# A change to a kernel

A Trainium2 kernel in raw Bass. Each change is traced through the code before it is run; then its result is given, and at the end why.

## The inputs

From the reference program:

~~~python
kernel_name = 'mk_gnn_preln_d1_gnn_r32_8086b9'
_drawn_inputs = setup_inputs
def setup_inputs(seed: int=0):
    np.random.seed(seed)
    _w = jnp.asarray
    def _rec_inputs():
        import jax
        import jax.numpy as jnp
        _gk = jax.random.key(seed)
        x = -0.000202 + 1 * jax.random.normal(jax.random.fold_in(_gk, 1), (50000, 128), jnp.float32)
        src = jax.random.randint(jax.random.fold_in(_gk, 2), (50000,), 0, 50000, jnp.int32)
        dst = jax.random.randint(jax.random.fold_in(_gk, 3), (50000,), 0, 50000, jnp.int32)
        _o = jnp.argsort(dst, stable=True)
        src = src[_o]
        dst = dst[_o]
        edge_attr_64 = 0.000155561 + 1.00019 * jax.random.normal(jax.random.fold_in(_gk, 11), (50000, 64), jnp.float32)
        return (x, src, dst, edge_attr_64)
    x, src, dst, edge_attr_64 = _rec_inputs()
    def _L0_gnn_setup():
        import jax, jax.numpy as jnp
        import numpy as np
        N_NODES, N_EDGES = (50000, 18750)
        NODE_DIM, EDGE_DIM = (128, 64)
        H, HD = (4, 32)
        key = jax.random.key(seed)
        k = jax.random.split(key, 6)
        node_features = jax.random.normal(k[0], (N_NODES, NODE_DIM), jnp.float32)
        edge_indices = jax.random.randint(k[1], (2, N_EDGES), 0, N_NODES, jnp.int32)
        edge_features = jax.random.normal(k[2], (N_EDGES, EDGE_DIM), jnp.float32)
        W_node = jax.random.normal(k[3], (H * HD, NODE_DIM), jnp.float32) / np.sqrt(NODE_DIM).astype(np.float32)
        W_edge = jax.random.normal(k[4], (H * HD, EDGE_DIM), jnp.float32) / np.sqrt(EDGE_DIM).astype(np.float32)
        a = jax.random.normal(k[5], (H, 3 * HD), jnp.float32)
        return {'node_features': node_features, 'edge_indices': edge_indices, 'edge_features': edge_features, 'W_node': W_node, 'W_edge': W_edge, 'a': a}
    _L0_gnn_all = _L0_gnn_setup()
    _L0_gnn_in = {k: v for k, v in _L0_gnn_all.items() if k in ('W_node', 'W_edge', 'a')}
    del _L0_gnn_all
    return {'x': x, 'src': src, 'dst': dst, 'edge_attr_64': edge_attr_64, 'L0_gnn_W_node': _L0_gnn_in['W_node'], 'L0_gnn_W_edge': _L0_gnn_in['W_edge'], 'L0_gnn_a': _L0_gnn_in['a']}
def setup_inputs(seed=0):
    import zlib
    import numpy as np
    out = dict(_drawn_inputs(seed))
    spreads = {}
    factors = {}
    for name, (base, spread) in spreads.items():
        noise = np.random.default_rng([zlib.crc32(name.encode()), seed]).standard_normal(out[name].shape)
        drawn = base * np.exp(spread * noise) if base else spread * noise
        out[name] = jnp.asarray(drawn.astype(out[name].dtype))
    for name, factor in factors.items():
        out[name] = (out[name] * factor).astype(out[name].dtype)
    return out
~~~

## The kernel

This version passes the check below. Parts that the changes do not touch are left out, as marked.

~~~python
import itertools
import numpy as np
import concourse.bass as bass
from concourse import mybir
from contextlib import ExitStack
LOOP = 15
class Step:
    def __init__(self, turn, at):
        self.turn, self.at = turn, at
    def __add__(self, n):
        return Step(self.turn, self.at + n)
    def value(self, scale=1, plus=0):
        const = scale * self.at + plus
        return const if self.turn is None else self.turn * (LOOP * scale) + const
    def turns(self, ring, scale=1, plus=0):
        const = scale * (self.at // ring) + plus
        return const if self.turn is None else self.turn * (LOOP // ring * scale) + const
def general_path(nc, x, src, dst, edge, out, flag, w_h, w_tgt, w_edge, ident, ones, ring, banks):
    f32, i32 = mybir.dt.float32, mybir.dt.int32
    ALU, ACT, AX = mybir.AluOpType, mybir.ActivationFunctionType, mybir.AxisListType
    N, D = x.shape
    E, K = edge.shape
    H = w_tgt.shape[1]
    HD = D // H
    HC = D + H
    EPS = 1e-5
    NEWTON = 3
    GT = 125
    TILES = E // GT
    assert TILES * GT == E and N == E
    node_table = nc.dram_tensor("node_table_scratch", (N, HC + H), f32, kind="Internal").ap()
    max_table = nc.dram_tensor("max_table_scratch", (N, H), f32, kind="Internal").ap()
    sum_table = nc.dram_tensor("sum_table_scratch", (N, H + 1), f32, kind="Internal").ap()
    edge_scratch = nc.dram_tensor("edge_scratch", (E, K), f32, kind="Internal").ap()
    ctx = ExitStack()
    with ctx:
        used = 0
        def tile(width):
            nonlocal used
            used += width
            return ring[0:GT, used - width:used]
        def sem(name):
            return ctx.enter_context(nc.semaphore(name))
        rows, centred, squares, relu, relu_T = tile(D), tile(D), tile(D), tile(D), ring[0:D, 4 * D:4 * D + GT]
        used += D
        total, mean, square_sum, variance, rstd, root = (tile(1) for _ in range(6))
# ... lines 47 to 52 left out
        z_a, z_b, att, positive, tile_max, old_max, new_max = (tile(H) for _ in range(7))
# ... lines 54 to 72 left out
        def applies(engine):
            return engine.If(engine.value_load(flag[0:1, 0:1], min_val=0, max_val=1) < 1)
# ... lines 75 to 118 left out
            def gather(tile, table, ids, gathered):
                gp.indirect_dma_start(out=tile, out_offset=None, in_=table,
                                      in_offset=bass.IndirectOffsetOnAxis(ap=ids, axis=0)).then_inc(gathered, 16)
            def scatter(table, tile, ids, written):
                gp.indirect_dma_start(out=table, out_offset=bass.IndirectOffsetOnAxis(ap=ids, axis=0), in_=tile,
                                      in_offset=None).then_inc(written, 16)
# ... lines 125 to 154 left out
            def same_destination(t, steps, k):
                nc.vector.tensor_copy(dst_f, dst_id).then_inc(steps, 1)
                nc.vector.tensor_copy(dst_fs, dst_ids).then_inc(steps, 1)
                dve.wait_ge(steps, k(2))
                nc.vector.tensor_scalar(equal, dst_fs, dst_f, None, ALU.is_equal).then_inc(steps, 1)
# ... lines 160 to 264 left out
        def _(pe):
            with applies(pe):
# ... lines 267 to 272 left out
                with pe.Fori(0, TILES) as t:
# ... lines 274 to 277 left out
                    pe.wait_ge(spread_ready, t + 1)
                    nc.tensor.matmul(p_a[0:GT, 0:H * GT], ones[0:GT, 0:GT], spread, start=True, stop=True).then_inc(spread_done, 1)
                with pe.Fori(0, TILES) as t:
                    pe.wait_ge(b_exp, t + 1)
                    nc.tensor.matmul(p_a[0:GT, 0:H + 1], equal, ex, start=True, stop=True).then_inc(b_summed, 1)
                with pe.Fori(0, TILES) as t:
                    pe.wait_ge(c_message, t + 1)
                    nc.tensor.matmul(p_a[0:GT, 0:D], equal, message, start=True, stop=True).then_inc(c_summed, 1)
def gat_layer(nc, x, src, dst, edge, w_node, w_edge, att, out):
    f32, i32, bf16 = mybir.dt.float32, mybir.dt.int32, mybir.dt.bfloat16
    ALU, ACT, AX = mybir.AluOpType, mybir.ActivationFunctionType, mybir.AxisListType
    N, D = x.shape
    E, K = edge.shape
    H = att.shape[0]
    HD = D // H
    EPS = 1e-5
    NEWTON = 3
    P = 128
    NT = 100
    UNITS = N // NT
    GU = 4
    STEPS = UNITS // GU
    GB = 5
    BU = GU * GB
    BATCHES = STEPS // GB
    UH = BU * H
    LONG = 3 * GB
    BR = LONG // GB
    SHORT = 5
    TURNED, MULTIPLIED, WEIGHED, SUMMED = 1, 2, 2 * GB, 2 * GB + 1
    COPIED, STORED = SUMMED + 1, SUMMED + 2
    AHEAD = 3
    HC = D + H
    UC, UP = 4, UNITS // 4
    BL = 125
    NB = E // BL
    BP, BC = 100, NB // 100
    assert UNITS * NT == N and STEPS * GU == UNITS and BATCHES * GB == STEPS and NB * BL == E
    assert UC * UP == UNITS and BP * BC == NB and 2 * K == P and D == P and N == E
    start_scratch = nc.dram_tensor("window_start_scratch", (UNITS,), i32, kind="Internal").ap()
    flag_scratch = nc.dram_tensor("same_as_before_scratch", (UNITS, H, P + 1), f32, kind="Internal").ap()
    rel_scratch = nc.dram_tensor("relative_node_scratch", (UNITS * P,), bf16, kind="Internal").ap()
    ctx = ExitStack()
    with ctx:
        def sb(name, shape, dt=f32):
            return ctx.enter_context(nc.sbuf_tensor(name, shape, dt))
        def pb(name, shape, dt=f32):
            return ctx.enter_context(nc.psum_tensor(name, shape, dt))
        def sem(name):
            return ctx.enter_context(nc.semaphore(name))
        ident = sb("ident", [P, P])
# ... lines 329 to 331 left out
        node_number = sb("node_number", [NT, 1])
# ... lines 333 to 337 left out
        w_h = sb("w_h", [D, HC])
        w_tgt = sb("w_tgt", [D, H])
        w_edge2 = sb("w_edge2", [P, 2, H])
# ... lines 341 to 352 left out
        hs = sb("hs", [P, BR, BU, HC])
        o = sb("o", [NT, GB, GU, D])
        mask = sb("mask", [P, SHORT, GU, NT])
        rel_row = sb("rel_row", [NT, GB, GU, P], bf16)
        maskT = sb("maskT", [NT, BR, BU, P], bf16)
        moments = sb("moments", [P, BR, BU, 2, 2, 3])
        wcol = sb("wcol", [P, BR, BU, H])
        rstd = sb("rstd", [P, BR, BU, 2])
# ... lines 361 to 386 left out
        ef = sb("ef", [P, GB, GU, K])
        efT = sb("efT", [P, SHORT, 2, P])
# ... lines 389 to 391 left out
        rsT = sb("rsT", [D, SHORT, GU, P])
        rnT = sb("rnT", [D, SHORT, GU, NT])
# ... lines 394 to 396 left out
        tgt = sb("tgt", [NT, BU, H])
# ... lines 398 to 400 left out
        z_src = sb("z_src", [P, BU, H])
        z_tgt = sb("z_tgt", [P, BU, H])
        z_a = sb("z_a", [P, BU, H])
# ... lines 404 to 419 left out
        wrow = sb("wrow", [UH, P])
        p_src = pb("p_src", [P, GU, P])
        p_node = pb("p_node", [P, 512])
        p_z = pb("p_z", [P, 512])
        p_misc = pb("p_misc", [P, 512])
        p_h = pb("p_h", [P, 2, 512])
        p_out = pb("p_out", [P, GU, D])
        p_att = pb("p_att", [P, 512])
        pn = p_node[:, 0:GU * NT].rearrange("p (u n) -> p u n", u=GU)
        pe_T = p_misc[:, 0:2 * P].rearrange("p (q e) -> p q e", q=2)
        ph = p_h[:, :, 0:2 * HC].rearrange("p b (u c) -> p b u c", u=2)
        p_edge = p_att[:, 0:BR * UH].rearrange("p (b u h) -> p b u h", b=BR, u=BU)
        p_tgt = p_att[0:NT, BR * UH:(BR + 1) * UH].rearrange("p (u h) -> p u h", u=BU)
        p_z3 = p_z[:, 0:3 * UH].rearrange("p (u k h) -> p u k h", u=BU, k=3)
        pz_T = p_z[0:UH, 3 * UH:3 * UH + P]
        pw_c = p_z[:, 3 * UH + P:4 * UH + P].rearrange("p (u h) -> p u h", u=BU)
# ... lines 436 to 449 left out
        edge_loaded = [sem(f"edge_loaded{i}") for i in range(GB)]
# ... lines 451 to 454 left out
        src_T, node_T, edge_T, maskT_ready = sem("src_T"), sem("node_T"), sem("edge_T"), sem("maskT_ready")
        src_T_sb, node_T_sb, edge_T_sb = sem("src_T_sb"), sem("node_T_sb"), sem("edge_T_sb")
        h_done, h_sb, tgt_done, edge_done = sem("h_done"), sem("h_sb"), sem("tgt_done"), sem("edge_done")
# ... lines 458 to 460 left out
        tgt_steps, tgt3_ready, z3_done = sem("tgt_steps"), sem("tgt3_ready"), sem("z3_done")
        z_steps, z_ready, z_T, flag_steps = sem("z_steps"), sem("z_ready"), sem("z_T"), sem("flag_steps")
        max_steps, mseg_ready, diff_ready = sem("max_steps"), sem("mseg_ready"), sem("diff_ready")
        em_ready, ex_ready = sem("em_ready"), sem("ex_ready")
        sum_steps, wrow_ready, w_T, w_col = sem("sum_steps"), sem("wrow_ready"), sem("w_T"), sem("w_col")
        held_steps, held_ready, held_summed, holds_ready = (sem("held_steps"), sem("held_ready"), sem("held_summed"),
                                                            sem("holds_ready"))
        windows = ExitStack()
        windows_path = windows.enter_context(nc.Block())
        def pipeline(engine, step):
            head, last = STORED + LONG - 1, STEPS + STORED
            turns = (STEPS - 1 - head) // LOOP
            for t in range(head):
                step(Step(None, t), t)
            with engine.Fori(0, turns) as turn:
                for t in range(head, head + LOOP):
                    step(Step(turn, t), t)
            for t in range(head + turns * LOOP, last):
                step(Step(None, t), t)
        def within(s, at_least=0):
            return s.turn is not None or at_least <= s.at < STEPS
        def wait(engine, semaphore, value):
            if not isinstance(value, int) or value > 0:
                engine.wait_ge(semaphore, value)
        def place(s):
            return (s.at // GB) % BR, slice(s.at % GB * GU, s.at % GB * GU + GU)
        @windows_path.sync
# ... lines 488 to 529 left out
            def step(t, at):
                for s in ([t + n for n in range(AHEAD)] if t.turn is None and at == 0 else []) + [t + AHEAD]:
                    if within(s):
                        load_rows(s)
                        load_nodes(s)
                        load_edges(s)
                        if s.at % GB == 0:
                            load_flags(s)
                s = t + -STORED
                if within(s):
                    sp.wait_ge(out_ready, s.value(1, 1))
                    sp.dma_start(out[bass.ds(s.value(GU * NT), GU * NT), :].rearrange("(u n) d -> n u d", u=GU),
                                 o[:, s.at % GB, :, :]).then_inc(out_stored[s.at % GB], 16)
# ... lines 543 to 577 left out
            def step(t, at):
                if t.turn is None and at == 0:
                    for k in range(3):
                        gather(t + k)
                if within(t + 3):
                    gather(t + 3)
            pipeline(gp, step)
        @windows_path.vector
        def _(dve):
# ... lines 587 to 653 left out
            def statistics(s, chain):
                b, us = place(s)
                dve.wait_ge(src_gathered[s.at % GB], s.turns(GB, 16 * GU, 16 * GU))
                flat = moments[:, b, :, :, :, :].rearrange("p u a c m -> p u a (c m)")
                for i, u in enumerate(range(us.start, us.stop)):
                    nc.vector.bn_stats(flat[:, u, 0, :], xs[:, s.at % GB, i, :]).then_inc(stats_raw, 1)
                    next(chain, None)
                dve.wait_ge(node_loaded[s.at % LONG], s.turns(LONG, 16, 16))
                for u in range(us.start, us.stop):
                    nc.vector.bn_stats(flat[0:NT, u, 1, :], xn[:, b, u, :]).then_inc(stats_raw, 1)
                    next(chain, None)
            def means(s):
                b, us = place(s)
                half = moments[:, b, us, :, :, :]
                wait(dve, node_relu, s.value(1, 1 - SHORT))
                dve.wait_ge(stats_raw, s.value(2 * GU, 2 * GU))
                nc.vector.scalar_tensor_tensor(negmean2[:, s.at % SHORT, :, :], half[:, :, :, 0, 1], -1.0, half[:, :, :, 1, 1],
                                               ALU.mult, ALU.subtract).then_inc(means_ready, 1)
            def masks(s):
                b, us = place(s)
                wait(dve, sums_done, s.value(1, 1 - SHORT))
                nc.vector.tensor_tensor(mask[:, s.at % SHORT, :, :], node_iota[:, :].unsqueeze(1).broadcast_to([P, GU, NT]),
                                        rel_col[:, bass.ds(s.value(GU), GU)].unsqueeze(2).broadcast_to([P, GU, NT]),
                                        ALU.is_equal).then_inc(mask_ready, 1)
            def row_masks(s):
                b, us = place(s)
                dve.wait_ge(rel_loaded[s.at % GB], s.turns(GB, 16, 16))
                wait(dve, z3_done, s.turns(GB, 1, 1 - BR))
                nc.vector.tensor_scalar(maskT[:, b, us, :], rel_row[:, s.at % GB, :, :], node_number[:, 0:1], None,
                                        ALU.is_equal).then_inc(maskT_ready, 1)
            def weigh(s):
                b, us = place(s)
                dve.wait_ge(w_col, s.turns(GB, 1, 1))
                wait(dve, sums_done, s.value(1, 1 - SHORT))
                nc.vector.tensor_tensor(v[:, s.at % SHORT, :, :].rearrange("p u (h j) -> p u h j", h=H),
                                        hs[:, b, us, 0:D].rearrange("p u (h j) -> p u h j", h=H),
                                        wcol[:, b, us, :].unsqueeze(3).broadcast_to([P, GU, H, HD]),
                                        ALU.mult).then_inc(v_ready, 1)
            def batch_of(s):
                return (s.at // GB) % BR, s.turns(GB)
            def variances(s):
                b, _ = batch_of(s)
                half = moments[:, b, :, :, :, :]
                k = lambda n: s.turns(GB, 4 + 3 * NEWTON, n)
                dve.wait_ge(means_ready, s.turns(GB, GB, GB))
                nc.vector.tensor_tensor(r4[:, :, :], half[:, :, :, 0, 1], half[:, :, :, 1, 1], ALU.subtract).then_inc(rstd_steps, 1)
                nc.vector.tensor_tensor(var4[:, :, :], half[:, :, :, 0, 2], half[:, :, :, 1, 2], ALU.add).then_inc(rstd_steps, 1)
                yield
                dve.wait_ge(rstd_steps, k(2))
                nc.vector.tensor_tensor(r4[:, :, :], r4[:, :, :], r4[:, :, :], ALU.mult).then_inc(rstd_steps, 1)
                nc.vector.tensor_scalar(var4[:, :, :], var4[:, :, :], 4.0 / D, 4.0 * EPS, ALU.mult, ALU.add).then_inc(rstd_steps, 1)
                yield
                dve.wait_ge(rstd_steps, k(4))
                nc.vector.tensor_tensor(var4[:, :, :], var4[:, :, :], r4[:, :, :], ALU.add).then_inc(var4_ready, 1)
                yield
                dve.wait_ge(var4_ready, s.turns(GB, 1, 1))
                nc.vector.tensor_scalar(rstd[:, b, :, :].bitcast(i32), var4[:, :, :].bitcast(i32), -0.5, float(0x5F3759DF),
                                        ALU.mult, ALU.add).then_inc(guess_ready, 1)
            def inverse_deviations(s):
                b, _ = batch_of(s)
                r = rstd[:, b, :, :]
                k = lambda n: s.turns(GB, 4 + 3 * NEWTON, n)
                dve.wait_ge(guess_ready, s.turns(GB, 1, 1))
                for i in range(NEWTON):
                    nc.vector.tensor_tensor(r4[:, :, :], r, r, ALU.mult).then_inc(rstd_steps, 1)
                    yield
                    dve.wait_ge(rstd_steps, k(5 + 3 * i))
                    nc.vector.scalar_tensor_tensor(r4[:, :, :], r4[:, :, :], -0.5, var4[:, :, :], ALU.mult, ALU.mult).then_inc(rstd_steps, 1)
                    yield
                    dve.wait_ge(rstd_steps, k(6 + 3 * i))
                    nc.vector.scalar_tensor_tensor(r, r4[:, :, :], 1.5, r, ALU.add, ALU.mult).then_inc(rstd_steps, 1)
                    yield
                    dve.wait_ge(rstd_steps, k(7 + 3 * i))
            def targets(s):
                b, _ = batch_of(s)
                dve.wait_ge(tgt_done, s.turns(GB, GB, GB))
                wait(dve, z3_done, s.turns(GB))
                k = lambda n: s.turns(GB, 5, n)
                nc.vector.tensor_tensor(tgt[:, :, :], p_tgt, rstd[0:NT, b, :, 1].unsqueeze(2).broadcast_to([NT, BU, H]),
                                        ALU.mult).then_inc(tgt_steps, 1)
                dve.wait_ge(h_sb, s.turns(GB, GB, GB))
                nc.vector.tensor_tensor(z_src[:, :, :], hs[:, b, :, D:HC], rstd[:, b, :, 0].unsqueeze(2).broadcast_to([P, BU, H]),
                                        ALU.mult).then_inc(z_steps, 1)
                yield
                dve.wait_ge(tgt_steps, k(1))
                nc.vector.tensor_copy(tgt3[:, :, 0, :], tgt[:, :, :]).then_inc(tgt_steps, 1)
                dve.wait_ge(edge_done, s.turns(GB, GB, GB))
                dve.wait_ge(z_steps, s.turns(GB, 4, 1))
                nc.vector.tensor_tensor(z_a[:, :, :], z_src[:, :, :], p_edge[:, b, :, :], ALU.add).then_inc(z_steps, 1)
                yield
                dve.wait_ge(tgt_steps, k(2))
                nc.vector.tensor_tensor(tgt_rest[:, :, :], tgt[:, :, :], tgt3[:, :, 0, :], ALU.subtract).then_inc(tgt_steps, 1)
                yield
                dve.wait_ge(tgt_steps, k(3))
                nc.vector.tensor_copy(tgt3[:, :, 1, :], tgt_rest[:, :, :]).then_inc(tgt_steps, 1)
                yield
                dve.wait_ge(tgt_steps, k(4))
                nc.vector.tensor_tensor(tgt_rest2[:, :, :], tgt_rest[:, :, :], tgt3[:, :, 1, :], ALU.subtract).then_inc(tgt_steps, 1)
                yield
                dve.wait_ge(tgt_steps, k(5))
                nc.vector.tensor_copy(tgt3[:, :, 2, :], tgt_rest2[:, :, :]).then_inc(tgt3_ready, 1)
            def attention(s):
                b, _ = batch_of(s)
                k = lambda n: s.turns(GB, 4, n)
                dve.wait_ge(z3_done, s.turns(GB, 1, 1))
                nc.vector.tensor_reduce(z_tgt[:, :, :], p_z3.rearrange("p u k h -> p u h k"), axis=AX.X, op=ALU.add).then_inc(z_steps, 1)
                yield
                dve.wait_ge(z_steps, k(3))
                nc.vector.tensor_tensor(z_b[:, :, :], z_a[:, :, :], z_tgt[:, :, :], ALU.add).then_inc(z_steps, 1)
                yield
                dve.wait_ge(z_steps, k(4))
                wait(dve, z_T, s.turns(GB))
                nc.vector.scalar_tensor_tensor(z_l[:, :, :], z_b[:, :, :], 0.2, z_b[:, :, :], ALU.mult, ALU.max).then_inc(z_ready, 1)
            def segments(s):
                b, _ = batch_of(s)
                dve.wait_ge(flags_loaded[b], s.turns(LONG, 16, 16))
                nc.vector.tensor_scalar(isend[:, :], flags[:, b, 1:P + 1], -1.0, 1.0, ALU.mult, ALU.add).then_inc(flag_steps, 1)
                nc.vector.tensor_tensor_scan(cfwd[:, :], flags[:, b, 0:P], ones[0:UH, :], 0.0, ALU.mult, ALU.add).then_inc(flag_steps, 1)
            def maxima(s):
                b, _ = batch_of(s)
                k = lambda n: s.turns(GB, 2, n)
                dve.wait_ge(z_T, s.turns(GB, 1, 1))
                nc.vector.tensor_tensor_scan(mfwd[:, :], flags[:, b, 0:P], pz_T, 0.0, ALU.mult, ALU.max).then_inc(max_steps, 1)
                yield
                dve.wait_ge(max_steps, k(1))
                dve.wait_ge(flag_steps, k(1))
                nc.vector.tensor_tensor(mend[:, :], mfwd[:, :], isend[:, :], ALU.mult).then_inc(max_steps, 1)
                yield
                dve.wait_ge(max_steps, k(2))
                wait(dve, em_ready, s.turns(GB))
                nc.vector.tensor_tensor_scan(mseg[:, ::-1], flags[:, b, 1:P + 1][:, ::-1], mend[:, ::-1], 0.0,
                                             ALU.mult, ALU.max).then_inc(mseg_ready, 1)
                yield
                dve.wait_ge(mseg_ready, s.turns(GB, 1, 1))
                wait(dve, ex_ready, s.turns(GB))
                nc.vector.tensor_tensor(diff[:, :], pz_T, mseg[:, :], ALU.subtract).then_inc(diff_ready, 1)
            def normalise(s):
                b, _ = batch_of(s)
                k = lambda n: s.turns(GB, 6, n)
                dve.wait_ge(ex_ready, s.turns(GB, 1, 1))
                nc.vector.tensor_tensor_scan(sfwd[:, :], flags[:, b, 0:P], ex[:, :], 0.0, ALU.mult, ALU.add).then_inc(sum_steps, 1)
                dve.wait_ge(em_ready, s.turns(GB, 1, 1))
                dve.wait_ge(flag_steps, s.turns(GB, 2, 2))
                nc.vector.scalar_tensor_tensor(rest[:, :], cfwd[:, :], float(E), em[:, :], ALU.subtract, ALU.mult).then_inc(sum_steps, 1)
                yield
                dve.wait_ge(sum_steps, k(2))
                nc.vector.tensor_tensor(den[:, :], sfwd[:, :], rest[:, :], ALU.subtract).then_inc(sum_steps, 1)
                yield
                dve.wait_ge(sum_steps, k(3))
                nc.vector.tensor_tensor(dend[:, :], den[:, :], isend[:, :], ALU.mult).then_inc(sum_steps, 1)
                yield
                dve.wait_ge(sum_steps, k(4))
                nc.vector.tensor_tensor_scan(dseg[:, ::-1], flags[:, b, 1:P + 1][:, ::-1], dend[:, ::-1], 0.0,
                                             ALU.mult, ALU.add).then_inc(sum_steps, 1)
                yield
                dve.wait_ge(sum_steps, k(5))
                nc.vector.reciprocal(rden[:, :], dseg[:, :]).then_inc(sum_steps, 1)
                yield
                dve.wait_ge(sum_steps, k(6))
                wait(dve, w_T, s.turns(GB))
                nc.vector.tensor_tensor(wrow[:, :], ex[:, :], rden[:, :], ALU.mult).then_inc(wrow_ready, 1)
            def weight_columns(s):
                b, _ = batch_of(s)
                dve.wait_ge(w_T, s.turns(GB, 1, 1))
                nc.vector.tensor_tensor(wcol[:, b, :, :], pw_c, rstd[:, b, :, 0].unsqueeze(2).broadcast_to([P, BU, H]),
                                        ALU.mult).then_inc(w_col, 1)
            def step(t, at):
                g = at % GB
                last_batch = t + -GB
                closing = at >= GB and within(last_batch + -g)
                ended = at >= 2 * GB and within(last_batch + -GB + -g)
                chain = iter(())
                if ended and g == 0:
                    weight_columns(last_batch + -GB)
                if closing and g != 1:
                    chain = (inverse_deviations, None, attention, maxima, normalise)[g](last_batch)
                if within(t):
                    statistics(t, chain)
                    means(t)
                    if g == 0 and at > 0 and within(t + GB):
                        nc.vector.tensor_copy(idx[:, (at // GB + 1) % BR, :],
                                              src_col[:, bass.ds(t.turns(GB, BU, BU), BU)]).then_inc(idx_ready, 1)
                    if g == GB - 1:
                        chain = itertools.chain(chain, variances(t))
                    if closing and g == 1:
                        chain = targets(last_batch)
                    next(chain, None)
                    row_masks(t)
                    next(chain, None)
                elif closing and g == 1:
                    chain = targets(last_batch)
                if closing and g == 1:
                    segments(last_batch)
                for _ in chain:
                    pass
                if within(t + -WEIGHED):
                    masks(t + -WEIGHED)
                    weigh(t + -WEIGHED)
            pipeline(dve, step)
        @windows_path.scalar
        def _(act):
            def relu_rows(s):
                b, us = place(s)
                act.wait_ge(means_ready, s.value(1, 1))
                wait(act, src_T, s.value(1, 1 - SHORT))
                for i, u in enumerate(range(us.start, us.stop)):
                    last = nc.scalar.activation(rs[:, s.at % SHORT, i, :], xs[:, s.at % GB, i, :], ACT.Relu, scale=2.0, bias=negmean2[:, s.at % SHORT, i, 0:1])
                last.then_inc(src_relu, 1)
                wait(act, node_T, s.value(1, 1 - SHORT))
                for i, u in enumerate(range(us.start, us.stop)):
                    last = nc.scalar.activation(rn[:, s.at % SHORT, i, :], xn[:, b, u, :], ACT.Relu, scale=2.0, bias=negmean2[0:NT, s.at % SHORT, i, 1:2])
                last.then_inc(node_relu, 1)
            def step(t, at):
                g = at % GB
                if at >= GB and within(t + -GB + -g) and g == 3:
                    act.wait_ge(mseg_ready, t.turns(GB))
                    wait(act, wrow_ready, t.turns(GB, 1, -1))
                    nc.scalar.activation(em[:, :], mseg[:, :], ACT.Exp, scale=-1.0).then_inc(em_ready, 1)
                    act.wait_ge(diff_ready, t.turns(GB))
                    nc.scalar.activation(ex[:, :], diff[:, :], ACT.Exp).then_inc(ex_ready, 1)
                if within(t):
                    relu_rows(t)
                s = t + -COPIED
                if within(s):
                    act.wait_ge(sums_done, s.value(1, 1))
                    wait(act, out_stored[s.at % GB], s.turns(GB, 16))
                    nc.scalar.copy(o[:, s.at % GB, :, :], p_out[0:NT, :, :]).then_inc(out_ready, 1)
                s = t + -MULTIPLIED
                if within(s):
                    b, us = place(s)
                    act.wait_ge(h_done, s.value(1, 1))
                    wait(act, v_ready, s.value(1, 1 - LONG))
                    nc.scalar.copy(hs[:, b, us, :].rearrange("p (q u) c -> p q u c", q=2), ph).then_inc(h_sb, 1)
                s = t + -TURNED
                if within(s):
                    act.wait_ge(edge_T, s.value(1, 1))
                    wait(act, edge_done, s.value(1, 1 - SHORT))
                    nc.scalar.copy(efT[:, s.at % SHORT, :, :], pe_T).then_inc(edge_T_sb, 1)
                    act.wait_ge(src_T, s.value(1, 1))
                    wait(act, h_done, s.value(1, 1 - SHORT))
                    nc.scalar.copy(rsT[:, s.at % SHORT, :, :], p_src[:, :, :]).then_inc(src_T_sb, 1)
                    act.wait_ge(node_T, s.value(1, 1))
                    wait(act, tgt_done, s.value(1, 1 - SHORT))
                    nc.scalar.copy(rnT[:, s.at % SHORT, :, :], pn).then_inc(node_T_sb, 1)
            pipeline(act, step)
        @windows_path.tensor
        def _(pe):
            pe.wait_ge(const_ready, 1)
            pe.wait_ge(pivots_cast, 1)
            for c in range(BC):
                last = nc.tensor.matmul(p_node[0:UP, c * BP:(c + 1) * BP], pivot[:, c:c + 1].broadcast_to([BP, UP]),
                                        ident[0:BP, 0:BP], start=True, stop=True)
            last.then_inc(pivots_spread, 1)
            pe.wait_ge(att_blocks, 3)
            nc.tensor.transpose(p_h[:, 0, 0:D], w_node_sb[:, :], ident[:, :])
# ... lines 909 to 913 left out
            for c in range(UC):
                last = nc.tensor.transpose(p_z[:, c * UP:(c + 1) * UP],
                                           src_winf[:, c, :], ident[0:UP, 0:UP])
            last.then_inc(src_turned, 1)
            pe.wait_ge(rel_ready, 1)
            for c in range(UC):
                last = nc.tensor.transpose(p_src[:, :, :].rearrange("p u e -> p (u e)")[:, c * UP:(c + 1) * UP],
                                           dst_rel[:, c, :], ident[0:UP, 0:UP])
            last.then_inc(rel_turned, 1)
            pe.wait_ge(held_ready, 1)
            nc.tensor.matmul(p_node[0:1, 0:1], held[:, :], ones[0:UP, 0:1], start=True, stop=True).then_inc(held_summed, 1)
            pe.wait_ge(w_ready, 4)
            pe.wait_ge(cols_ready, 2)
            pe.wait_ge(holds_ready, 1)
            def sums(s):
                b, us = place(s)
                wait(pe, out_ready, s.value())
                pe.wait_ge(node_loaded[s.at % LONG], s.turns(LONG, 16, 16))
                pe.wait_ge(v_ready, s.value(1, 1))
                for i, u in enumerate(range(us.start, us.stop)):
                    nc.tensor.matmul(p_out[0:NT, i, :], ident[0:NT, 0:NT], xn[:, b, u, :], start=True, stop=False)
                    last = nc.tensor.matmul(p_out[0:NT, i, :], mask[:, s.at % SHORT, i, :], v[:, s.at % SHORT, i, :], start=False, stop=True)
                last.then_inc(sums_done, 1)
            def products(s):
                b, us = place(s)
                pe.wait_ge(src_T_sb, s.value(1, 1))
                wait(pe, h_sb, s.value())
                for i in range(GU):
                    last = nc.tensor.matmul(ph[:, i // 2, i % 2, :], rsT[:, s.at % SHORT, i, :], w_h[:, :], start=True, stop=True)
                last.then_inc(h_done, 1)
                pe.wait_ge(edge_T_sb, s.value(1, 1))
                wait(pe, tgt_steps, s.turns(GB, 5, -4))
                wait(pe, z_steps, s.turns(GB, 4, -2))
                for q in range(2):
                    u = us.start + 2 * q
                    last = nc.tensor.matmul(p_edge[:, b, u:u + 2, :], efT[:, s.at % SHORT, q, :], w_edge2[:, :, :],
                                            start=True, stop=True)
                last.then_inc(edge_done, 1)
                pe.wait_ge(node_T_sb, s.value(1, 1))
                for i, u in enumerate(range(us.start, us.stop)):
                    last = nc.tensor.matmul(p_tgt[:, u, :], rnT[:, s.at % SHORT, i, :], w_tgt[:, :], start=True, stop=True)
                last.then_inc(tgt_done, 1)
            def transposes(s):
                b, us = place(s)
                pe.wait_ge(edge_loaded[s.at % GB], s.turns(GB, 16 * GU, 16 * GU))
                wait(pe, edge_T_sb, s.value())
                for q in range(2):
                    last = nc.tensor.transpose(pe_T[:, q, :], ef[:, s.at % GB, 2 * q:2 * q + 2, :].rearrange("p u k -> p (u k)"),
                                               ident[:, :])
                last.then_inc(edge_T, 1)
                pe.wait_ge(src_relu, s.value(1, 1))
                wait(pe, src_T_sb, s.value())
                for i in range(GU):
                    last = nc.tensor.transpose(p_src[:, i, :], rs[:, s.at % SHORT, i, :], ident[:, :])
                last.then_inc(src_T, 1)
                pe.wait_ge(node_relu, s.value(1, 1))
                wait(pe, node_T_sb, s.value())
                for i in range(GU):
                    last = nc.tensor.transpose(pn[:, i, :], rn[:, s.at % SHORT, i, :], ident[0:NT, 0:NT])
                last.then_inc(node_T, 1)
            def step(t, at):
                g = at % GB
                batch = at >= GB and within(t + -GB + -g)
                b = (at // GB - 1) % BR
                if batch and g == 2:
                    pe.wait_ge(tgt3_ready, t.turns(GB))
                    pe.wait_ge(maskT_ready, t.turns(GB, GB))
                    wait(pe, w_col, t.turns(GB, 1, -1))
                    for u in range(BU):
                        last = nc.tensor.matmul(p_z3[:, u, :, :], maskT[:, b, u, :], tgt3[:, u, :, :], start=True, stop=True)
                    last.then_inc(z3_done, 1)
                if within(t + -MULTIPLIED):
                    products(t + -MULTIPLIED)
                if within(t + -TURNED):
                    transposes(t + -TURNED)
                if within(t + -SUMMED):
                    sums(t + -SUMMED)
                if batch and g == 2:
                    pe.wait_ge(z_ready, t.turns(GB))
                    nc.tensor.transpose(pz_T, z_l[:, :, :].rearrange("p u h -> p (u h)"), ident[:, :]).then_inc(z_T, 1)
                if batch and g == 4:
                    pe.wait_ge(wrow_ready, t.turns(GB))
                    nc.tensor.transpose(pw_c.rearrange("p u h -> p (u h)"), wrow[:, :], ident[0:UH, 0:UH]).then_inc(w_T, 1)
            pipeline(pe, step)
        windows.close()
        general_path(nc, x, src, dst, edge, out, windows_hold, w_h[:, :], w_tgt[:, :], w_edge2[:, 0, :], ident, ones,
                     hs[:, :, :, :].rearrange("p b u c -> p (b u c)"), (p_node, p_misc))
_INS = ['x', 'src', 'dst', 'edge_attr_64', 'L0_gnn_W_node', 'L0_gnn_W_edge', 'L0_gnn_a']
def kernel(**inputs):
    import numpy as _np
    import concourse.bacc as _bacc
    from concourse import mybir as _mybir
    from concourse.bass_utils import run_bass_kernel_spmd as _run
    nc = _bacc.Bacc("TRN2", target_bir_lowering=False, num_devices=1)
    arrays, args = {}, []
    for name in _INS:
        a = _np.ascontiguousarray(inputs[name])
        arrays[f"in_{name}_dram"] = a
        args.append(nc.dram_tensor(f"in_{name}_dram", a.shape, _mybir.dt.from_np(a.dtype), kind="ExternalInput").ap())
    out = nc.dram_tensor("out_0_dram", arrays["in_x_dram"].shape, _mybir.dt.float32, kind="ExternalOutput").ap()
    gat_layer(nc, *args, out)
    r = _run(nc, [arrays], core_ids=[0])
    return r.results[0]["out_0_dram"]
~~~

## The check

Each version is built for the chip and then run in the instruction-level simulator with its race detector on. The run must end, and the outputs must be finite and agree with the reference within bounds. A version can fail by a data race, a semaphore race, a deadlock, NaN or inf, wrong values, a read of memory that it has not written, or a refusal by the build. The simulator fills memory that was never written with NaN and refuses most reads of bytes that still belong to an earlier tile.

## Change 1, to the kernel above

~~~diff
--- before.py
+++ after.py
@@ -3,7 +3,7 @@
 import concourse.bass as bass
 from concourse import mybir
 from contextlib import ExitStack
-LOOP = 15
+LOOP = 20
 class Step:
     def __init__(self, turn, at):
         self.turn, self.at = turn, at
@@ -301,10 +301,10 @@
     BU = GU * GB
     BATCHES = STEPS // GB
     UH = BU * H
-    LONG = 3 * GB
+    LONG = 4 * GB
     BR = LONG // GB
-    SHORT = 5
-    TURNED, MULTIPLIED, WEIGHED, SUMMED = 1, 2, 2 * GB, 2 * GB + 1
+    SHORT = 4
+    TURNED, TURNED_OUT, MULTIPLIED, HELD, WEIGHED, SUMMED = 0, 1, 2, 3, 3 * GB - 1, 3 * GB
     COPIED, STORED = SUMMED + 1, SUMMED + 2
     AHEAD = 3
     HC = D + H
@@ -354,7 +354,7 @@
         o = sb("o", [NT, GB, GU, D])
         mask = sb("mask", [P, SHORT, GU, NT])
         rel_row = sb("rel_row", [NT, GB, GU, P], bf16)
-        maskT = sb("maskT", [NT, BR, BU, P], bf16)
+        maskT = sb("maskT", [NT, 2, BU, P], bf16)
         moments = sb("moments", [P, BR, BU, 2, 2, 3])
         wcol = sb("wcol", [P, BR, BU, H])
         rstd = sb("rstd", [P, BR, BU, 2])
@@ -421,15 +421,14 @@
         p_src = pb("p_src", [P, GU, P])
         p_node = pb("p_node", [P, 512])
         p_z = pb("p_z", [P, 512])
-        p_misc = pb("p_misc", [P, 512])
         p_h = pb("p_h", [P, 2, 512])
         p_out = pb("p_out", [P, GU, D])
-        p_att = pb("p_att", [P, 512])
+        p_att = pb("p_att", [P, 2, 512])
         pn = p_node[:, 0:GU * NT].rearrange("p (u n) -> p u n", u=GU)
-        pe_T = p_misc[:, 0:2 * P].rearrange("p (q e) -> p q e", q=2)
+        pe_T = p_h[:, :, 2 * HC:2 * HC + P]
         ph = p_h[:, :, 0:2 * HC].rearrange("p b (u c) -> p b u c", u=2)
-        p_edge = p_att[:, 0:BR * UH].rearrange("p (b u h) -> p b u h", b=BR, u=BU)
-        p_tgt = p_att[0:NT, BR * UH:(BR + 1) * UH].rearrange("p (u h) -> p u h", u=BU)
+        p_edge = p_att[:, :, 0:UH].rearrange("p b (u h) -> p b u h", u=BU)
+        p_tgt = p_att[0:NT, :, UH:2 * UH].rearrange("p b (u h) -> p b u h", u=BU)
         p_z3 = p_z[:, 0:3 * UH].rearrange("p (u k h) -> p u k h", u=BU, k=3)
         pz_T = p_z[0:UH, 3 * UH:3 * UH + P]
         pw_c = p_z[:, 3 * UH + P:4 * UH + P].rearrange("p (u h) -> p u h", u=BU)
@@ -468,8 +467,8 @@
         windows = ExitStack()
         windows_path = windows.enter_context(nc.Block())
         def pipeline(engine, step):
-            head, last = STORED + LONG - 1, STEPS + STORED
-            turns = (STEPS - 1 - head) // LOOP
+            head, last = LONG + HELD + 1, STEPS + STORED + 1
+            turns = (STEPS - GB - head) // LOOP
             for t in range(head):
                 step(Step(None, t), t)
             with engine.Fori(0, turns) as turn:
@@ -678,8 +677,8 @@
             def row_masks(s):
                 b, us = place(s)
                 dve.wait_ge(rel_loaded[s.at % GB], s.turns(GB, 16, 16))
-                wait(dve, z3_done, s.turns(GB, 1, 1 - BR))
-                nc.vector.tensor_scalar(maskT[:, b, us, :], rel_row[:, s.at % GB, :, :], node_number[:, 0:1], None,
+                wait(dve, z3_done, s.turns(GB, 1, -1))
+                nc.vector.tensor_scalar(maskT[:, b % 2, us, :], rel_row[:, s.at % GB, :, :], node_number[:, 0:1], None,
                                         ALU.is_equal).then_inc(maskT_ready, 1)
             def weigh(s):
                 b, us = place(s)
@@ -729,7 +728,7 @@
                 dve.wait_ge(tgt_done, s.turns(GB, GB, GB))
                 wait(dve, z3_done, s.turns(GB))
                 k = lambda n: s.turns(GB, 5, n)
-                nc.vector.tensor_tensor(tgt[:, :, :], p_tgt, rstd[0:NT, b, :, 1].unsqueeze(2).broadcast_to([NT, BU, H]),
+                nc.vector.tensor_tensor(tgt[:, :, :], p_tgt[:, b % 2, :, :], rstd[0:NT, b, :, 1].unsqueeze(2).broadcast_to([NT, BU, H]),
                                         ALU.mult).then_inc(tgt_steps, 1)
                 dve.wait_ge(h_sb, s.turns(GB, GB, GB))
                 nc.vector.tensor_tensor(z_src[:, :, :], hs[:, b, :, D:HC], rstd[:, b, :, 0].unsqueeze(2).broadcast_to([P, BU, H]),
@@ -739,7 +738,7 @@
                 nc.vector.tensor_copy(tgt3[:, :, 0, :], tgt[:, :, :]).then_inc(tgt_steps, 1)
                 dve.wait_ge(edge_done, s.turns(GB, GB, GB))
                 dve.wait_ge(z_steps, s.turns(GB, 4, 1))
-                nc.vector.tensor_tensor(z_a[:, :, :], z_src[:, :, :], p_edge[:, b, :, :], ALU.add).then_inc(z_steps, 1)
+                nc.vector.tensor_tensor(z_a[:, :, :], z_src[:, :, :], p_edge[:, b % 2, :, :], ALU.add).then_inc(z_steps, 1)
                 yield
                 dve.wait_ge(tgt_steps, k(2))
                 nc.vector.tensor_tensor(tgt_rest[:, :, :], tgt[:, :, :], tgt3[:, :, 0, :], ALU.subtract).then_inc(tgt_steps, 1)
@@ -756,6 +755,7 @@
                 b, _ = batch_of(s)
                 k = lambda n: s.turns(GB, 4, n)
                 dve.wait_ge(z3_done, s.turns(GB, 1, 1))
+                wait(dve, w_T, s.turns(GB))
                 nc.vector.tensor_reduce(z_tgt[:, :, :], p_z3.rearrange("p u k h -> p u h k"), axis=AX.X, op=ALU.add).then_inc(z_steps, 1)
                 yield
                 dve.wait_ge(z_steps, k(3))
@@ -768,6 +768,7 @@
                 b, _ = batch_of(s)
                 dve.wait_ge(flags_loaded[b], s.turns(LONG, 16, 16))
                 nc.vector.tensor_scalar(isend[:, :], flags[:, b, 1:P + 1], -1.0, 1.0, ALU.mult, ALU.add).then_inc(flag_steps, 1)
+                yield
                 nc.vector.tensor_tensor_scan(cfwd[:, :], flags[:, b, 0:P], ones[0:UH, :], 0.0, ALU.mult, ALU.add).then_inc(flag_steps, 1)
             def maxima(s):
                 b, _ = batch_of(s)
@@ -817,16 +818,29 @@
                 dve.wait_ge(w_T, s.turns(GB, 1, 1))
                 nc.vector.tensor_tensor(wcol[:, b, :, :], pw_c, rstd[:, b, :, 0].unsqueeze(2).broadcast_to([P, BU, H]),
                                         ALU.mult).then_inc(w_col, 1)
+                yield
             def step(t, at):
                 g = at % GB
-                last_batch = t + -GB
-                closing = at >= GB and within(last_batch + -g)
-                ended = at >= 2 * GB and within(last_batch + -GB + -g)
-                chain = iter(())
-                if ended and g == 0:
-                    weight_columns(last_batch + -GB)
-                if closing and g != 1:
-                    chain = (inverse_deviations, None, attention, maxima, normalise)[g](last_batch)
+                closing = at >= GB and within(t + -GB + -g)
+                ended = at >= 2 * GB and within(t + -2 * GB + -g)
+                begins, ends = [], []
+                if closing:
+                    if g == 0:
+                        begins.append(inverse_deviations(t + -GB))
+                    if g == 2:
+                        ends.append(targets(t + -GB))
+                    if g == 3:
+                        ends.append(segments(t + -GB))
+                    if g == 4:
+                        ends.append(attention(t + -GB))
+                if ended:
+                    if g == 1:
+                        begins.append(maxima(t + -2 * GB))
+                    if g == 3:
+                        begins.append(normalise(t + -2 * GB))
+                    if g == 4:
+                        ends.append(weight_columns(t + -2 * GB))
+                chain = itertools.chain(*begins)
                 if within(t):
                     statistics(t, chain)
                     means(t)
@@ -834,20 +848,18 @@
                         nc.vector.tensor_copy(idx[:, (at // GB + 1) % BR, :],
                                               src_col[:, bass.ds(t.turns(GB, BU, BU), BU)]).then_inc(idx_ready, 1)
                     if g == GB - 1:
-                        chain = itertools.chain(chain, variances(t))
-                    if closing and g == 1:
-                        chain = targets(last_batch)
+                        ends.append(variances(t))
+                    chain = itertools.chain(chain, *ends)
                     next(chain, None)
                     row_masks(t)
                     next(chain, None)
-                elif closing and g == 1:
-                    chain = targets(last_batch)
-                if closing and g == 1:
-                    segments(last_batch)
+                else:
+                    chain = itertools.chain(chain, *ends)
+                if within(t + -WEIGHED):
+                    masks(t + -WEIGHED)
                 for _ in chain:
                     pass
                 if within(t + -WEIGHED):
-                    masks(t + -WEIGHED)
                     weigh(t + -WEIGHED)
             pipeline(dve, step)
         @windows_path.scalar
@@ -865,11 +877,11 @@
                 last.then_inc(node_relu, 1)
             def step(t, at):
                 g = at % GB
-                if at >= GB and within(t + -GB + -g) and g == 3:
-                    act.wait_ge(mseg_ready, t.turns(GB))
-                    wait(act, wrow_ready, t.turns(GB, 1, -1))
+                if at >= 2 * GB and within(t + -2 * GB + -g) and g == 2:
+                    act.wait_ge(mseg_ready, t.turns(GB, 1, -1))
+                    wait(act, wrow_ready, t.turns(GB, 1, -2))
                     nc.scalar.activation(em[:, :], mseg[:, :], ACT.Exp, scale=-1.0).then_inc(em_ready, 1)
-                    act.wait_ge(diff_ready, t.turns(GB))
+                    act.wait_ge(diff_ready, t.turns(GB, 1, -1))
                     nc.scalar.activation(ex[:, :], diff[:, :], ACT.Exp).then_inc(ex_ready, 1)
                 if within(t):
                     relu_rows(t)
@@ -878,13 +890,14 @@
                     act.wait_ge(sums_done, s.value(1, 1))
                     wait(act, out_stored[s.at % GB], s.turns(GB, 16))
                     nc.scalar.copy(o[:, s.at % GB, :, :], p_out[0:NT, :, :]).then_inc(out_ready, 1)
-                s = t + -MULTIPLIED
+                s = t + -HELD
                 if within(s):
                     b, us = place(s)
                     act.wait_ge(h_done, s.value(1, 1))
+                    act.wait_ge(edge_T, s.value(1, 3) if s.turn is not None else min(s.at + 3, STEPS))
                     wait(act, v_ready, s.value(1, 1 - LONG))
                     nc.scalar.copy(hs[:, b, us, :].rearrange("p (q u) c -> p q u c", q=2), ph).then_inc(h_sb, 1)
-                s = t + -TURNED
+                s = t + -TURNED_OUT
                 if within(s):
                     act.wait_ge(edge_T, s.value(1, 1))
                     wait(act, edge_done, s.value(1, 1 - SHORT))
@@ -934,33 +947,41 @@
                     nc.tensor.matmul(p_out[0:NT, i, :], ident[0:NT, 0:NT], xn[:, b, u, :], start=True, stop=False)
                     last = nc.tensor.matmul(p_out[0:NT, i, :], mask[:, s.at % SHORT, i, :], v[:, s.at % SHORT, i, :], start=False, stop=True)
                 last.then_inc(sums_done, 1)
+            def bank_of_h(t):
+                s = t + -MULTIPLIED
+                if within(s):
+                    pe.wait_ge(src_T_sb, s.value(1, 1))
+                    wait(pe, h_sb, s.value())
+                if within(t + -1):
+                    pe.wait_ge(edge_T_sb, (t + -1).value(1, 1))
+                elif t.at > 0 and within(s):
+                    pe.wait_ge(edge_T_sb, STEPS)
+                if within(s):
+                    for i in range(GU):
+                        last = nc.tensor.matmul(ph[:, i // 2, i % 2, :], rsT[:, s.at % SHORT, i, :], w_h[:, :], start=True, stop=True)
+                    last.then_inc(h_done, 1)
+                if within(t):
+                    wait(pe, h_sb, (t + -MULTIPLIED).value())
+                    pe.wait_ge(edge_loaded[t.at % GB], t.turns(GB, 16 * GU, 16 * GU))
+                    for q in range(2):
+                        last = nc.tensor.transpose(pe_T[:, q, :], ef[:, t.at % GB, 2 * q:2 * q + 2, :].rearrange("p u k -> p (u k)"),
+                                                   ident[:, :])
+                    last.then_inc(edge_T, 1)
             def products(s):
                 b, us = place(s)
-                pe.wait_ge(src_T_sb, s.value(1, 1))
-                wait(pe, h_sb, s.value())
-                for i in range(GU):
-                    last = nc.tensor.matmul(ph[:, i // 2, i % 2, :], rsT[:, s.at % SHORT, i, :], w_h[:, :], start=True, stop=True)
-                last.then_inc(h_done, 1)
                 pe.wait_ge(edge_T_sb, s.value(1, 1))
-                wait(pe, tgt_steps, s.turns(GB, 5, -4))
-                wait(pe, z_steps, s.turns(GB, 4, -2))
+                wait(pe, tgt_steps, s.turns(GB, 5, -9))
+                wait(pe, z_steps, s.turns(GB, 4, -6))
                 for q in range(2):
                     u = us.start + 2 * q
-                    last = nc.tensor.matmul(p_edge[:, b, u:u + 2, :], efT[:, s.at % SHORT, q, :], w_edge2[:, :, :],
+                    last = nc.tensor.matmul(p_edge[:, b % 2, u:u + 2, :], efT[:, s.at % SHORT, q, :], w_edge2[:, :, :],
                                             start=True, stop=True)
                 last.then_inc(edge_done, 1)
                 pe.wait_ge(node_T_sb, s.value(1, 1))
                 for i, u in enumerate(range(us.start, us.stop)):
-                    last = nc.tensor.matmul(p_tgt[:, u, :], rnT[:, s.at % SHORT, i, :], w_tgt[:, :], start=True, stop=True)
+                    last = nc.tensor.matmul(p_tgt[:, b % 2, u, :], rnT[:, s.at % SHORT, i, :], w_tgt[:, :], start=True, stop=True)
                 last.then_inc(tgt_done, 1)
             def transposes(s):
-                b, us = place(s)
-                pe.wait_ge(edge_loaded[s.at % GB], s.turns(GB, 16 * GU, 16 * GU))
-                wait(pe, edge_T_sb, s.value())
-                for q in range(2):
-                    last = nc.tensor.transpose(pe_T[:, q, :], ef[:, s.at % GB, 2 * q:2 * q + 2, :].rearrange("p u k -> p (u k)"),
-                                               ident[:, :])
-                last.then_inc(edge_T, 1)
                 pe.wait_ge(src_relu, s.value(1, 1))
                 wait(pe, src_T_sb, s.value())
                 for i in range(GU):
@@ -973,31 +994,35 @@
                 last.then_inc(node_T, 1)
             def step(t, at):
                 g = at % GB
-                batch = at >= GB and within(t + -GB + -g)
-                b = (at // GB - 1) % BR
-                if batch and g == 2:
+                closing = at >= GB and within(t + -GB + -g)
+                ended = at >= 2 * GB and within(t + -2 * GB + -g)
+                b = (at // GB - 1) % 2
+                if closing and g == 3:
                     pe.wait_ge(tgt3_ready, t.turns(GB))
                     pe.wait_ge(maskT_ready, t.turns(GB, GB))
-                    wait(pe, w_col, t.turns(GB, 1, -1))
+                    wait(pe, diff_ready, t.turns(GB, 1, -1))
+                    wait(pe, w_col, t.turns(GB, 1, -2))
                     for u in range(BU):
                         last = nc.tensor.matmul(p_z3[:, u, :, :], maskT[:, b, u, :], tgt3[:, u, :, :], start=True, stop=True)
                     last.then_inc(z3_done, 1)
+                if within(t + -SUMMED):
+                    sums(t + -SUMMED)
+                bank_of_h(t)
                 if within(t + -MULTIPLIED):
                     products(t + -MULTIPLIED)
                 if within(t + -TURNED):
                     transposes(t + -TURNED)
-                if within(t + -SUMMED):
-                    sums(t + -SUMMED)
-                if batch and g == 2:
+                if ended and g == 3:
+                    pe.wait_ge(wrow_ready, t.turns(GB, 1, -1))
+                    nc.tensor.transpose(pw_c.rearrange("p u h -> p (u h)"), wrow[:, :], ident[0:UH, 0:UH]).then_inc(w_T, 1)
+                if closing and g == 4:
                     pe.wait_ge(z_ready, t.turns(GB))
+                    wait(pe, w_col, t.turns(GB, 1, -1))
                     nc.tensor.transpose(pz_T, z_l[:, :, :].rearrange("p u h -> p (u h)"), ident[:, :]).then_inc(z_T, 1)
-                if batch and g == 4:
-                    pe.wait_ge(wrow_ready, t.turns(GB))
-                    nc.tensor.transpose(pw_c.rearrange("p u h -> p (u h)"), wrow[:, :], ident[0:UH, 0:UH]).then_inc(w_T, 1)
             pipeline(pe, step)
         windows.close()
         general_path(nc, x, src, dst, edge, out, windows_hold, w_h[:, :], w_tgt[:, :], w_edge2[:, 0, :], ident, ones,
-                     hs[:, :, :, :].rearrange("p b u c -> p (b u c)"), (p_node, p_misc))
+                     hs[:, :, :, :].rearrange("p b u c -> p (b u c)"), (p_node, p_att[:, 0, :]))
 _INS = ['x', 'src', 'dst', 'edge_attr_64', 'L0_gnn_W_node', 'L0_gnn_W_edge', 'L0_gnn_a']
 def kernel(**inputs):
     import numpy as _np
~~~

### Trace

1. The diff, in order:
- `LOOP` 15→20, `LONG` 15→20 (`BR` 3→4), `SHORT` 5→4, new stage offsets.
- `maskT` goes from `BR` slots to two.
- `p_misc` goes. `p_att` becomes two banks indexed by `b % 2`. `pe_T` moves into `p_h` columns 264..391.
- `pipeline` bounds change.
- DVE: waits in `row_masks`, `targets` and `attention` change, `segments` and `weight_columns` become generators, and the schedule changes.
- ACT: the exponentials move to g=2 of the second batch after, and the h copy moves to `HELD`=3 with an `edge_T` wait.
- PE: `bank_of_h` is new, and `products`, z3, `pw_c` and `pz_T` get new waits.
- `general_path` gets `p_att[:, 0, :]`.

2. Space. N=50000 gives UNITS=500, STEPS=125, 25 batches, UH=80, HC=132. The pipeline's views of p_z use 240+128+80=448 columns, p_h 392 and p_att 160 per bank, all within 512. In SBUF, `hs` grows by 10560 bytes and the other `BR` tiles grow, while `maskT` drops 5120 and the `SHORT` tiles shrink. Net growth is a few KiB. The total cannot be formed because declarations are left out.

3. Loop bounds. `head`=24, `turns`=(125-5-24)//20=4, so the loops cover 24..103, then a straight tail to 142. Inside a loop `within` is always true. No look-ahead passed to `within` goes beyond 103+5=108, below 125, and the furthest look-back is 24-17=7. 20 divides by 5, 4, 20 and two batches, so every static slot repeats correctly. The last store, s=124, falls at t=141.

4. Can ACT read a `p_h` bank while PE writes it? At PE step t, `bank_of_h` writes h for t-2, then edge transposes for t. ACT's h copy at step t has s=t-3. It waits `h_done` ≥ t-2 and `edge_T` ≥ s+3 = t, so all PE writes of step t-1 are finished. PE's step t h matmuls wait `h_sb` ≥ t-2 (copy t-3 finished) and `edge_T_sb` ≥ t (edge copy t-1 finished). At t=1, h is skipped and `edge_T_sb` ≥ 1 guards the transposes. At t=2, it is ≥ 2. At t=126, `elif` waits for 125, and ACT's `min(s.at + 3, STEPS)` caps at 125. Both reads are fenced on both sides, in the same two banks.

5. Does that close a cycle? ACT step t needs PE only up to step t-1: `h_done` t-2, `edge_T` t, `src_T` t, `node_T` t, `sums_done` t-15. PE step t needs ACT step t. In `relu_rows(t)`, `src_T` ≥ t-3 is old and `means_ready` t+1 comes from DVE step t before its ends. The order is acyclic.

6. `p_att`. Batch B is written at PE steps 5B+2..5B+6 into bank B%2. `targets(B)` runs at DVE step 5B+7. For batch B, PE waits `tgt_steps` ≥ 5B-9 = 5(B-2)+1, the `p_tgt` read of B-2, and `z_steps` ≥ 4B-6 = 4(B-2)+2, its `z_a` read of `p_edge`. B=2 gives 1 and 2; B=1 is negative and skipped. While DVE reads B, PE fills B+1 in the other bank. `targets(B)` also wants `h_sb` ≥ 5B+5, which ACT makes at step 5B+7. ACT's prerequisite `means(t)` precedes the ends chain, so no deadlock arises.

7. `maskT` with two slots. `row_masks` waits `z3_done` ≥ B-1, which covers batch B-2, the previous owner. z3 reads `(at // GB - 1) % 2` = B%2 at t=5B+8 after `maskT_ready` ≥ 5B+5. The slots agree.

8. The `p_z` bank, by step:
- 5B+8: z3(B) waits `diff_ready` ≥ B (pz_T of B-1 read at 5B+6) and `w_col` ≥ B-1. Then `pw_c`(B-1) is transposed after `wrow_ready` ≥ B.
- 5B+9: `attention(B)` waits `z3_done` ≥ B+1 and the added `w_T` ≥ B, so PE is idle in this bank. `weight_columns(B-1)` follows on DVE.
- 5B+9 on PE: `pz_T`(B) waits `z_ready` ≥ B+1 and `w_col` ≥ B, after both reads.
- 5B+11: `maxima(B)` waits `z_T` ≥ B+1. The next PE write is z3(B+1) at 5B+13, held by `diff_ready` ≥ B+1.

The question was whether `pw_c`, written after z3, could meet the `attention` reduction. The added `w_T` wait is what stops it. The Trainium skill's PSUM page makes any two engines in one bank and quadrant a collision, so this order matters, and it holds. The writes are start/stop groups, so cleared flags lose no partial sum.

9. Flags and the softmax. `segments(B+1)` runs at 5B+13, the same step as `normalise(B)`, which still reads `isend` and `cfwd`. `normalise` is in `begins` and `segments` in `ends`. `itertools.chain(chain, *ends)` exhausts `begins` first, and the wait for sum step 6 follows `dend`, so the overwrite comes later. ACT at 5B+12 waits `mseg_ready` and `diff_ready` ≥ B+1, made at 5B+11, and `wrow_ready` ≥ B before overwriting `em` and `ex`. `normalise(B)` waits `ex_ready` ≥ B+1.

10. Lifetimes at the end. `weigh(s)` is at s+14. For s=5B that is the step where `weight_columns(B)` drains just before it. The `hs` slot is rewritten for s+20 after `v_ready` ≥ s+1. `mask` and `v` with four slots wait `sums_done` ≥ s-3, reached at PE step s+11. `rstd` slot b is read at 5B+14 and rewritten at 5B+24. Batch 24's `weight_columns` drains in DVE step 134 and sums reach t=139, both inside the tail.

11. Chains. A generator left unfinished would lose increments, but `for _ in chain` drains it each step, in the `else` branch too. `weight_columns` and `segments` are now generators and appear only in these lists.

12. Loads and gathers. The waits inside `load_nodes`, `load_flags`, `load_edges` and `gather` are partly left out, as are the prologue lines that use PSUM. In the printed places, `flags` is last read at 5B+13 and its reload belongs to SP step 5B+17. `xn` is last read at s+15 and reloaded at s+17. Both stay in an order that counting waits can satisfy. Removed `p_misc` has no printed use left.

13. Weighing. No fault follows from the printed lines. The riskiest new access is ACT reading h and edge transposes from banks that PE refills every step. It is closed by `act.wait_ge(edge_T, s.value(1, 3) ...)` with PE's `h_sb` and `edge_T_sb` waits. The remaining risk lies in unseen lines and the SBUF total. The forecast is a pass.

Verdict before the run: it passes the check (chance of passing: 83 in 100).

### Result

The version passed the check.

## Why change 1 passed

A near version failed with a data race:

~~~text
PsumBankConflict: PSUM bank conflict (core 0): Activation READ(p_h) and the earlier PE WRITE(p_h) both use PSUM bank 3, partitions 0-31, and nothing orders them: the earlier instruction is PE instruction #42 and engine Activation is only synchronized with PE instructions through #41.
Prior Instruction I-11087 :  PE Matmult wait:S[edge_loaded2]>=64 out=[dt.float32@p_h_set+264:[[1024, 128], [1, 128]]] in=[dt.float32@ident_set:[[128, 128], [1, 128]], dt.float32@ef_set+512:[[1280, 128], [1, 128]]] start_tensor_calc=True stop_tensor_calc=True is_transpose=True tile_size=(128, 128) tile_position=(0, 0) 
[cut]
~~~

From that version to this one:

~~~diff
--- before.py
+++ after.py
@@ -895,4 +895,5 @@
                     b, us = place(s)
                     act.wait_ge(h_done, s.value(1, 1))
+                    act.wait_ge(edge_T, s.value(1, 3) if s.turn is not None else min(s.at + 3, STEPS))
                     wait(act, v_ready, s.value(1, 1 - LONG))
                     nc.scalar.copy(hs[:, b, us, :].rearrange("p (q u) c -> p q u c", q=2), ph).then_inc(h_sb, 1)
~~~

The change moves the edge transposes into the banks of the h products: `pe_T = p_h[:, :, 2 * HC:2 * HC + P]`. Before the change `pe_T` lay in `p_misc`, so `h_done` alone put the Activation copy of `ph` after the earlier PE writes to its banks.

In `bank_of_h` the PE raises `h_done` on the last h matmul and only then issues the transposes of step t. At t=2 that is h for s=0, followed by transposes that wait `edge_loaded2` ≥ 64. The copy of s=0 waits `h_done` ≥ 1, which says nothing about those transposes.

The near version stopped there. Activation was synchronized through PE #41 and the conflict is with #42, a transpose reading `ef_set+512` (slot 2, q=0) and writing `p_h_set+264`. Column 264 is 2·HC, in bank 3 beside the h data.

The one added line waits `edge_T` ≥ s+3 = 3, which comes after the transposes of steps 0, 1 and 2. At the tail `min(s.at + 3, STEPS)` caps the value at 125, the last one reached. Later PE writes wait on `h_sb` and `edge_T_sb`.

The deciding rule is from the PSUM page and the message: two engines must not touch one bank and quadrant unordered, even at different columns. On the chip such a collision would raise an error; not run there.

The trace in hindsight. The forecast was right. Step 4 decided it: it paired the h copy with both kinds of PE write into `p_h` and rested on `edge_T` ≥ s+3, the line whose absence broke the near version. One detail of step 1 is false: it lists `targets` among the functions whose waits change, but the diff changes only the bank index of `p_tgt` and `p_edge` there. No later step rests on that detail. The recount agrees: 4 loop turns over 24..103, stores ending at t=141, `tgt_steps` 5B-9, 448 columns in the pipeline's views of `p_z`. Step 12 rested on the left-out loads and gathers, and step 2 on a space total it could not form; the pass settles both for the build and the simulator.

To carry over. When a buffer is moved into a PSUM bank that another engine already reads, check that each such read waits for every PE write issued into that bank, or that the PE write waits for the read, including writes to other columns issued after the increment the reader waits on.
